# Retuned schedule constants, and a cap on the indirect row transfers under way in the expert scatter and gather

A Trainium2 kernel in raw Bass, reviewed for correctness before it was run.

## The reference

~~~python
import numpy as np
import jax
import jax.numpy as jnp
def _softmax(x, axis=-1):
    return jax.nn.softmax(x, axis=axis)
def _gelu(x):
    return jax.nn.gelu(x, approximate=True)
def _silu(x):
    return jax.nn.silu(x)
def _sigmoid(x):
    return jax.nn.sigmoid(x)
def _layernorm(x, axis=-1, eps=1e-05):
    m = jnp.mean(x, axis=axis, keepdims=True)
    v = jnp.var(x, axis=axis, keepdims=True)
    return (x - m) / jnp.sqrt(v + eps)
def _scatter_add(tgt, idx, src, axis=0):
    return tgt.at[idx].add(src)
def _segment_sum(src, seg, n):
    return jax.ops.segment_sum(src, seg, n)
kernel_name = 'mk_macaron_d2_jaxref_r8_16f5ef'
def setup_inputs(seed: int=0):
    np.random.seed(seed)
    _w = jnp.asarray
    def _L0_attn_setup():
        import jax, jax.numpy as jnp
        import numpy as np
        D_MODEL, D_STATE, EXPAND, D_CONV, HEADDIM = (128, 128, 2, 4, 64)
        D_INNER = EXPAND * D_MODEL
        NHEADS = D_INNER // HEADDIM
        NGROUPS = 1
        CONV_DIM = D_INNER + 2 * NGROUPS * D_STATE
        D_IN_PROJ = 2 * D_INNER + 2 * NGROUPS * D_STATE + NHEADS
        BATCH, SEQ = (2, 512)
        EPS = 1e-05
        def _mamba2(u, in_proj_w, conv_w, conv_b, dt_bias, A_log, Dp, norm_w, out_proj_w):
            b, l, _ = u.shape
            zxbcdt = u @ in_proj_w.T
            z, xBC, dt = jnp.split(zxbcdt, [D_INNER, D_INNER + CONV_DIM], axis=-1)
            xBC = jnp.transpose(xBC, (0, 2, 1))
            xBC = jax.lax.conv_general_dilated(xBC, conv_w[:, None, :], window_strides=(1,), padding=[(D_CONV - 1, 0)], feature_group_count=CONV_DIM, dimension_numbers=('NCH', 'OIH', 'NCH'))
            xBC = jax.nn.silu(jnp.transpose(xBC, (0, 2, 1)) + conv_b)
            x, Bm, Cm = jnp.split(xBC, [D_INNER, D_INNER + NGROUPS * D_STATE], axis=-1)
            dt = jax.nn.softplus(dt + dt_bias)
            A = -jnp.exp(A_log)
            xh = x.reshape(b, l, NHEADS, HEADDIM)
            dt_t, x_t = (jnp.moveaxis(dt, 1, 0), jnp.moveaxis(xh, 1, 0))
            B_t, C_t = (jnp.moveaxis(Bm, 1, 0), jnp.moveaxis(Cm, 1, 0))
            def step(h, inputs):
                dtk, xk, Bk, Ck = inputs
                decay = jnp.exp(dtk * A)
                h = h * decay[:, :, None, None] + dtk[:, :, None, None] * xk[..., None] * Bk[:, None, None, :]
                y = jnp.einsum('bhpn,bn->bhp', h, Ck)
                return (h, y)
            h0 = jnp.zeros((b, NHEADS, HEADDIM, D_STATE), u.dtype)
            _, ys = jax.lax.scan(step, h0, (dt_t, x_t, B_t, C_t))
            y = jnp.moveaxis(ys, 0, 1) + Dp[None, None, :, None] * xh
            y = y.reshape(b, l, D_INNER)
            y = y * jax.nn.silu(z)
            y = y * jax.lax.rsqrt(jnp.mean(y * y, axis=-1, keepdims=True) + EPS) * norm_w
            return y @ out_proj_w.T
        key = jax.random.key(seed)
        ks = jax.random.split(key, 6)
        sn = lambda k, shape, sc: jax.random.normal(k, shape, jnp.float32) * sc
        dt = jnp.linspace(0.001, 0.1, NHEADS)
        return {'x': sn(ks[0], (BATCH, SEQ, D_MODEL), 1.0), 'ln_w': jnp.ones((D_MODEL,), jnp.float32), 'ln_b': jnp.zeros((D_MODEL,), jnp.float32), 'in_proj_w': sn(ks[1], (D_IN_PROJ, D_MODEL), D_MODEL ** (-0.5)), 'conv_w': sn(ks[2], (CONV_DIM, D_CONV), D_CONV ** (-0.5)), 'conv_b': jnp.zeros((CONV_DIM,), jnp.float32), 'dt_bias': jnp.log(jnp.expm1(dt)).astype(jnp.float32), 'A_log': jnp.log(jnp.arange(1, NHEADS + 1, dtype=jnp.float32)), 'D': jnp.ones((NHEADS,), jnp.float32), 'norm_w': jnp.ones((D_INNER,), jnp.float32), 'out_proj_w': sn(ks[3], (D_MODEL, D_INNER), D_INNER ** (-0.5))}
    _L0_attn_in = _L0_attn_setup()
    def _L0_ffn_setup():
        import jax, jax.numpy as jnp
        import numpy as np
        key = jax.random.key(seed)
        ks = jax.random.split(key, 5)
        B, S, D_in, D_out, E, R = (4, 128, 128, 128, 8, 16)
        x = jax.random.normal(ks[0], (B, S, D_in), dtype=jnp.float32)
        weight = jax.random.normal(ks[1], (D_out, D_in), dtype=jnp.float32) / np.sqrt(D_in)
        gate_w = jax.random.normal(ks[2], (E, D_in), dtype=jnp.float32) / np.sqrt(D_in)
        lora_U = jax.random.normal(ks[3], (E, R, D_in), dtype=jnp.float32) / np.sqrt(D_in)
        lora_V = jax.random.normal(ks[4], (E, D_out, R), dtype=jnp.float32) / np.sqrt(R)
        return {'x': x, 'weight': weight, 'gate_w': gate_w, 'lora_U': lora_U, 'lora_V': lora_V}
    _L0_ffn_in = _L0_ffn_setup()
    def _L1_attn_setup():
        import jax, jax.numpy as jnp
        import numpy as np
        N_HEAD = 16
        key = jax.random.key(seed)
        ks = jax.random.split(key, 10)
        C = 128
        B, T = (4, 1024)
        s = 1.0 / np.sqrt(C)
        return {'x': jax.random.normal(ks[0], (B, T, C), dtype=jnp.float32), 'Wq': jax.random.normal(ks[1], (C, C), dtype=jnp.float32) * s, 'bq': jax.random.normal(ks[2], (C,), dtype=jnp.float32) * s, 'Wk': jax.random.normal(ks[3], (C, C), dtype=jnp.float32) * s, 'bk': jax.random.normal(ks[4], (C,), dtype=jnp.float32) * s, 'Wv': jax.random.normal(ks[5], (C, C), dtype=jnp.float32) * s, 'bv': jax.random.normal(ks[6], (C,), dtype=jnp.float32) * s, 'Wp': jax.random.normal(ks[7], (C, C), dtype=jnp.float32) * s, 'bp': jax.random.normal(ks[8], (C,), dtype=jnp.float32) * s}
    _L1_attn_in = _L1_attn_setup()
    def _L1_ffn_setup():
        import jax, jax.numpy as jnp
        import numpy as np
        HIDDEN_SIZE = 128
        NUM_EXPERTS = 8
        MOE_INTERMEDIATE_SIZE = 176
        NUM_EXPERTS_PER_TOK = 2
        SHARED_EXPERT_INTERMEDIATE_SIZE = 352
        B, T = (2, 128)
        W_SCALE = 0.02
        key = jax.random.key(seed)
        ks = jax.random.split(key, 8)
        H, E, I, SI = (HIDDEN_SIZE, NUM_EXPERTS, MOE_INTERMEDIATE_SIZE, SHARED_EXPERT_INTERMEDIATE_SIZE)
        return {'x': jax.random.normal(ks[0], (B, T, H), jnp.float32), 'gate_w': jax.random.normal(ks[1], (E, H), jnp.float32) * W_SCALE, 'experts_gate_up': jax.random.normal(ks[2], (E, 2 * I, H), jnp.float32) * W_SCALE, 'experts_down': jax.random.normal(ks[3], (E, H, I), jnp.float32) * W_SCALE, 'shared_gate_w': jax.random.normal(ks[4], (SI, H), jnp.float32) * W_SCALE, 'shared_up_w': jax.random.normal(ks[5], (SI, H), jnp.float32) * W_SCALE, 'shared_down_w': jax.random.normal(ks[6], (H, SI), jnp.float32) * W_SCALE, 'shared_expert_gate_w': jax.random.normal(ks[7], (1, H), jnp.float32) * W_SCALE}
    _L1_ffn_in = _L1_ffn_setup()
    _d = {'L0_attn_x': _L0_attn_in['x'], 'L0_attn_ln_w': _L0_attn_in['ln_w'], 'L0_attn_ln_b': _L0_attn_in['ln_b'], 'L0_attn_in_proj_w': _L0_attn_in['in_proj_w'], 'L0_attn_conv_w': _L0_attn_in['conv_w'], 'L0_attn_conv_b': _L0_attn_in['conv_b'], 'L0_attn_dt_bias': _L0_attn_in['dt_bias'], 'L0_attn_A_log': _L0_attn_in['A_log'], 'L0_attn_D': _L0_attn_in['D'], 'L0_attn_norm_w': _L0_attn_in['norm_w'], 'L0_attn_out_proj_w': _L0_attn_in['out_proj_w'], 'L0_ffn_weight': _L0_ffn_in['weight'], 'L0_ffn_gate_w': _L0_ffn_in['gate_w'], 'L0_ffn_lora_U': _L0_ffn_in['lora_U'], 'L0_ffn_lora_V': _L0_ffn_in['lora_V'], 'L1_attn_Wq': _L1_attn_in['Wq'], 'L1_attn_bq': _L1_attn_in['bq'], 'L1_attn_Wk': _L1_attn_in['Wk'], 'L1_attn_bk': _L1_attn_in['bk'], 'L1_attn_Wv': _L1_attn_in['Wv'], 'L1_attn_bv': _L1_attn_in['bv'], 'L1_attn_Wp': _L1_attn_in['Wp'], 'L1_attn_bp': _L1_attn_in['bp'], 'L1_ffn_gate_w': _L1_ffn_in['gate_w'], 'L1_ffn_experts_gate_up': _L1_ffn_in['experts_gate_up'], 'L1_ffn_experts_down': _L1_ffn_in['experts_down'], 'L1_ffn_shared_gate_w': _L1_ffn_in['shared_gate_w'], 'L1_ffn_shared_up_w': _L1_ffn_in['shared_up_w'], 'L1_ffn_shared_down_w': _L1_ffn_in['shared_down_w'], 'L1_ffn_shared_expert_gate_w': _L1_ffn_in['shared_expert_gate_w']}
    _x0 = _d['L0_attn_x']
    _d['L0_attn_x'] = jax.random.normal(jax.random.fold_in(jax.random.key(seed), 1), (2, 2048, 128), dtype=_x0.dtype)
    del _x0
    return _d
def reference(L0_attn_x, L0_attn_ln_w, L0_attn_ln_b, L0_attn_in_proj_w, L0_attn_conv_w, L0_attn_conv_b, L0_attn_dt_bias, L0_attn_A_log, L0_attn_D, L0_attn_norm_w, L0_attn_out_proj_w, L0_ffn_weight, L0_ffn_gate_w, L0_ffn_lora_U, L0_ffn_lora_V, L1_attn_Wq, L1_attn_bq, L1_attn_Wk, L1_attn_bk, L1_attn_Wv, L1_attn_bv, L1_attn_Wp, L1_attn_bp, L1_ffn_gate_w, L1_ffn_experts_gate_up, L1_ffn_experts_down, L1_ffn_shared_gate_w, L1_ffn_shared_up_w, L1_ffn_shared_down_w, L1_ffn_shared_expert_gate_w):
    def _L0_attn_ref(x, ln_w, ln_b, in_proj_w, conv_w, conv_b, dt_bias, A_log, D, norm_w, out_proj_w):
        import jax, jax.numpy as jnp
        import numpy as np
        D_MODEL, D_STATE, EXPAND, D_CONV, HEADDIM = (128, 128, 2, 4, 64)
        D_INNER = EXPAND * D_MODEL
        NHEADS = D_INNER // HEADDIM
        NGROUPS = 1
        CONV_DIM = D_INNER + 2 * NGROUPS * D_STATE
        D_IN_PROJ = 2 * D_INNER + 2 * NGROUPS * D_STATE + NHEADS
        BATCH, SEQ = (2, 512)
        EPS = 1e-05
        def _mamba2(u, in_proj_w, conv_w, conv_b, dt_bias, A_log, Dp, norm_w, out_proj_w):
            b, l, _ = u.shape
            zxbcdt = u @ in_proj_w.T
            z, xBC, dt = jnp.split(zxbcdt, [D_INNER, D_INNER + CONV_DIM], axis=-1)
            xBC = jnp.transpose(xBC, (0, 2, 1))
            xBC = jax.lax.conv_general_dilated(xBC, conv_w[:, None, :], window_strides=(1,), padding=[(D_CONV - 1, 0)], feature_group_count=CONV_DIM, dimension_numbers=('NCH', 'OIH', 'NCH'))
            xBC = jax.nn.silu(jnp.transpose(xBC, (0, 2, 1)) + conv_b)
            x, Bm, Cm = jnp.split(xBC, [D_INNER, D_INNER + NGROUPS * D_STATE], axis=-1)
            dt = jax.nn.softplus(dt + dt_bias)
            A = -jnp.exp(A_log)
            xh = x.reshape(b, l, NHEADS, HEADDIM)
            dt_t, x_t = (jnp.moveaxis(dt, 1, 0), jnp.moveaxis(xh, 1, 0))
            B_t, C_t = (jnp.moveaxis(Bm, 1, 0), jnp.moveaxis(Cm, 1, 0))
            def step(h, inputs):
                dtk, xk, Bk, Ck = inputs
                decay = jnp.exp(dtk * A)
                h = h * decay[:, :, None, None] + dtk[:, :, None, None] * xk[..., None] * Bk[:, None, None, :]
                y = jnp.einsum('bhpn,bn->bhp', h, Ck)
                return (h, y)
            h0 = jnp.zeros((b, NHEADS, HEADDIM, D_STATE), u.dtype)
            _, ys = jax.lax.scan(step, h0, (dt_t, x_t, B_t, C_t))
            y = jnp.moveaxis(ys, 0, 1) + Dp[None, None, :, None] * xh
            y = y.reshape(b, l, D_INNER)
            y = y * jax.nn.silu(z)
            y = y * jax.lax.rsqrt(jnp.mean(y * y, axis=-1, keepdims=True) + EPS) * norm_w
            return y @ out_proj_w.T
        mu = jnp.mean(x, -1, keepdims=True)
        var = jnp.mean((x - mu) ** 2, -1, keepdims=True)
        xn = (x - mu) * jax.lax.rsqrt(var + EPS) * ln_w + ln_b
        return x + _mamba2(xn, in_proj_w, conv_w, conv_b, dt_bias, A_log, D, norm_w, out_proj_w)
    def _L0_ffn_ref(x, weight, gate_w, lora_U, lora_V):
        import jax, jax.numpy as jnp
        import numpy as np
        scaling = 1.0 / lora_U.shape[1]
        B, S, D_in = x.shape
        xt = x.reshape(-1, D_in)
        gate = jax.nn.softmax(xt @ gate_w.T, axis=-1)
        base = xt @ weight.T
        t = jnp.einsum('nh,erh->ner', xt, lora_U)
        lora = jnp.einsum('ne,eor,ner->no', gate, lora_V, t)
        out = base + scaling * lora
        return out.reshape(B, S, -1)
    def _L1_attn_ref(x, Wq, bq, Wk, bk, Wv, bv, Wp, bp):
        import jax, jax.numpy as jnp
        import numpy as np
        N_HEAD = 16
        B, T, C = x.shape
        H = N_HEAD
        d = C // H
        def proj_heads(W, b):
            h = x @ W.T + b
            return h.reshape(B, T, H, d).transpose(0, 2, 1, 3)
        q = proj_heads(Wq, bq)
        k = proj_heads(Wk, bk)
        v = proj_heads(Wv, bv)
        q = jax.nn.softmax(q, axis=-1)
        k = jax.nn.softmax(k, axis=-1)
        k_sum = k.sum(axis=-2, keepdims=True)
        D_inv = 1.0 / (q * k_sum).sum(axis=-1, keepdims=True)
        context = jnp.einsum('bhnd,bhnv->bhdv', k, v)
        out = jnp.einsum('bhqd,bhdv->bhqv', q, context)
        out = out * D_inv + q
        out = out.transpose(0, 2, 1, 3).reshape(B, T, C)
        return out @ Wp.T + bp
    def _L1_ffn_ref(x, gate_w, experts_gate_up, experts_down, shared_gate_w, shared_up_w, shared_down_w, shared_expert_gate_w):
        import jax, jax.numpy as jnp
        import numpy as np
        HIDDEN_SIZE = 128
        NUM_EXPERTS = 8
        MOE_INTERMEDIATE_SIZE = 176
        NUM_EXPERTS_PER_TOK = 2
        SHARED_EXPERT_INTERMEDIATE_SIZE = 352
        B, T = (2, 128)
        W_SCALE = 0.02
        Bx, Tx, H = x.shape
        E = gate_w.shape[0]
        I = experts_down.shape[2]
        x_flat = x.reshape(Bx * Tx, H)
        logits = x_flat @ gate_w.T
        scores = jax.nn.softmax(logits, axis=-1)
        _, topk_ids = jax.lax.top_k(scores, NUM_EXPERTS_PER_TOK)
        in_topk = jax.nn.one_hot(topk_ids, E, dtype=x.dtype).sum(axis=1)
        w = scores * in_topk
        gu = jnp.einsum('nh,eih->nei', x_flat, experts_gate_up)
        g, u = (gu[..., :I], gu[..., I:])
        h = jax.nn.silu(g) * u
        expert_out = jnp.einsum('nei,ehi->neh', h, experts_down)
        out = jnp.einsum('neh,ne->nh', expert_out, w)
        shared = jax.nn.silu(x_flat @ shared_gate_w.T) * (x_flat @ shared_up_w.T) @ shared_down_w.T
        shared_weight = jax.nn.sigmoid(x_flat @ shared_expert_gate_w.T)
        out = out + shared_weight * shared
        return out.reshape(Bx, Tx, H)
    x = L0_attn_x
    x = x + 0.5 * _L0_ffn_ref(_layernorm(x, axis=-1), L0_ffn_weight, L0_ffn_gate_w, L0_ffn_lora_U, L0_ffn_lora_V)
    x = x + _L0_attn_ref(_layernorm(x, axis=-1), L0_attn_ln_w, L0_attn_ln_b, L0_attn_in_proj_w, L0_attn_conv_w, L0_attn_conv_b, L0_attn_dt_bias, L0_attn_A_log, L0_attn_D, L0_attn_norm_w, L0_attn_out_proj_w)
    x = x + 0.5 * _L0_ffn_ref(_layernorm(x, axis=-1), L0_ffn_weight, L0_ffn_gate_w, L0_ffn_lora_U, L0_ffn_lora_V)
    x = x + 0.5 * _L1_ffn_ref(_layernorm(x, axis=-1), L1_ffn_gate_w, L1_ffn_experts_gate_up, L1_ffn_experts_down, L1_ffn_shared_gate_w, L1_ffn_shared_up_w, L1_ffn_shared_down_w, L1_ffn_shared_expert_gate_w)
    x = x + _L1_attn_ref(_layernorm(x, axis=-1), L1_attn_Wq, L1_attn_bq, L1_attn_Wk, L1_attn_bk, L1_attn_Wv, L1_attn_bv, L1_attn_Wp, L1_attn_bp)
    x = x + 0.5 * _L1_ffn_ref(_layernorm(x, axis=-1), L1_ffn_gate_w, L1_ffn_experts_gate_up, L1_ffn_experts_down, L1_ffn_shared_gate_w, L1_ffn_shared_up_w, L1_ffn_shared_down_w, L1_ffn_shared_expert_gate_w)
    return x
_drawn_inputs = setup_inputs
def setup_inputs(seed=0):
    import zlib
    import numpy as np
    out = dict(_drawn_inputs(seed))
    spreads = {'L0_attn_ln_w': (1.0, 0.2),
     'L0_attn_ln_b': (0.0, 0.1),
     'L0_attn_conv_b': (0.0, 0.1),
     'L0_attn_D': (1.0, 0.6),
     'L0_attn_norm_w': (1.0, 0.2)}
    factors = {'L0_ffn_gate_w': 4.598,
     'L0_ffn_lora_U': 3.076,
     'L0_ffn_lora_V': 3.075,
     'L1_attn_bq': 8.0,
     'L1_attn_Wk': 4.376,
     'L1_attn_bk': 8.0,
     'L1_ffn_gate_w': 8.0,
     'L1_ffn_experts_gate_up': 8.0,
     'L1_ffn_experts_down': 8.0,
     'L1_ffn_shared_gate_w': 8.0,
     'L1_ffn_shared_up_w': 8.0,
     'L1_ffn_shared_down_w': 8.0,
     'L1_ffn_shared_expert_gate_w': 8.0}
    for name, (base, spread) in spreads.items():
        noise = np.random.default_rng([zlib.crc32(name.encode()), seed]).standard_normal(out[name].shape)
        drawn = base * np.exp(spread * noise) if base else spread * noise
        out[name] = jnp.asarray(drawn.astype(out[name].dtype))
    for name, factor in factors.items():
        out[name] = (out[name] * factor).astype(out[name].dtype)
    return out
~~~

## The kernel before

This version passed the check below.

Parts that the change does not touch are left out, as marked.

~~~python
from contextlib import ExitStack
from itertools import accumulate
import numpy as np
import concourse.bass as bass
import concourse.mybir as mybir
from concourse.alu_op_type import AluOpType as ALU
ACT = mybir.ActivationFunctionType
F32 = mybir.dt.float32
BF16 = mybir.dt.bfloat16
U32 = mybir.dt.uint32
I32 = mybir.dt.int32
AX = mybir.AxisListType
P = 128
BATCH, SEQ, DM = 2, 2048, 128
TILES_PER_BLOCK = 4
T4 = range(TILES_PER_BLOCK)
BT = TILES_PER_BLOCK * P
NBLK = BATCH * SEQ // BT
BLK_PER_BATCH = SEQ // BT
E0, RANK = 8, 16
UG = E0 * RANK + E0
HEADS, HDIM, DSTATE, DCONV = 4, 64, 128, 4
DINNER = HEADS * HDIM
XBC_CHUNKS = (DINNER + 2 * DSTATE) // P
CH_B, CH_C = DINNER // P, DINNER // P + 1
HALO = DCONV - 1
CHUNKS = 3
E1, IEXP, ISHARED = 8, 176, 352
TOPK = 2
IHALF = IEXP // 2
SCH = 3
SCW = -(-ISHARED // (2 * SCH)) * 2
GATES = E1 + 1
GB = 2
NGROUP = NBLK // GB
NT = GB * TILES_PER_BLOCK
MAXT = (TOPK * NT * P + E1 * (P - 1)) // P
PAIRS = -(-MAXT // 2)
ROUNDS = 2
ZERO_TILES = 8
ZERO_LOADS = -(-MAXT // ZERO_TILES)
AHEADS, ADIM = 16, 8
QKV = 3 * DM
VW = QKV + 1
ND = DM + AHEADS
FFN0_W = (P, DM, UG, DM)
PROJ_W = (XBC_CHUNKS * P, DINNER + HEADS, XBC_CHUNKS * DCONV, XBC_CHUNKS, 1, 1)
SCAN_W = (HEADS, HEADS, HEADS, DINNER // P, DINNER // P * DM, P, P)
GATES_W = (E1, GATES, E1 * E1, NT, MAXT, SCH * SCW, SCH * SCW, SCH * DM)
ATTN_W = (AHEADS, QKV, QKV, DM, DM)
EPS = 1e-5
ATANH = [2.0 / (2 * k + 1) for k in range(8)]
STEP = 26.1
MAMBA_AT = 15.9
CHUNK_AT = 29.6
GAP = 6.0
FINISH_AT = 11.7
AGAIN = 3.31
GATED_AT = 17.1
SORTED_AT = 10.8
PAIR_AT = 25.3
PACE = 3.36
COMBINED_AT = 15.0
KV_AT = 57.0
SECOND_AT = [189.0, 216.0, 233.0, 276.0, 297.0, 286.0, 372.0, 415.0]
GATED_AGAIN_AT = 40.6
FIRST = [STEP * b for b in range(NBLK)]
MAMBA = [t + MAMBA_AT for t in FIRST]
CHUNK = [[t + CHUNK_AT + GAP * j for j in T4] for t in MAMBA]
FINISH = [t[3] + FINISH_AT for t in CHUNK]
FFN0 = sorted([(FIRST[b], 0, b) for b in range(NBLK)] + [(FINISH[b] + AGAIN, 1, b) for b in range(NBLK)])
SECOND = [FIRST[7] + t for t in SECOND_AT]
GATED = [t + GATED_AT for t in FINISH] + [t + GATED_AGAIN_AT for t in SECOND]
SORTED = [GATED[GB * g + GB - 1] + SORTED_AT for g in range(ROUNDS * NGROUP)]
PAIR = [[SORTED[g] + PAIR_AT + PACE * k for k in range(PAIRS)] for g in range(ROUNDS * NGROUP)]
COMBINED = [PAIR[i // GB][-1] + COMBINED_AT + 10.0 * (i % GB) for i in range(ROUNDS * NBLK)]
KV = [COMBINED[b] + KV_AT for b in range(4)] + [max(COMBINED[b] + KV_AT, SECOND[b - 4] + 16.0) for b in range(4, NBLK)]
FFN0_AT = {(again, b): i for i, (_, again, b) in enumerate(FFN0)}
SEMAPHORES = """
x0 x1 x2 x3 x4 x5 x6 x7 w_ffn0 w_proj w_scan w_gates w_experts w_attn const a_exp
f0_var f0_rstd f0_shift f0_xn f0_turn f0_xT f0_ug f0_sub f0_exp f0_tg f0_tgT f0_tT f0_out f0_res
m_var m_rstd m_shift m_xn m_sum m_turn m_xT m_z m_silu_z m_dtraw m_neg m_spexp m_dta m_sums m_exps m_dtr
m_xbc m_tap m_halo_in m_halo_out m_conv m_cv m_seg m_tr m_G m_xt m_gm m_D m_decay m_xdt m_xds m_dx m_M m_S m_Y
m_state m_stateq m_y m_gated m_sq m_rrms m_gturn m_gT m_out m_res
g_var g_rstd g_shift g_xn g_turn g_xT g_logits g_sub g_sgexp g_exp g_any g_weight s_gate s_up s_silu s_h s_down s_res
r_before r_rank r_free r_slot r_expert zero0 zero1 scatter0 scatter1
sx0 sx1 sx2 sx3 e_tr e_xT e_gu e_silu e_h e_trh e_hT e_down e_y sy0 sy1 sy2 sy3 gather0 gather1 c_add store
k_var k_rstd k_shift k_xn k_turn k_xT k_qkv k_bias k_sub k_exp k_k k_q k_ctx k_ctxsum k_cm
o_turn o_qT o_bias o_num o_div o_addq o_turn2 o_oT o_proj o_res
dve pool
""".split()
WINDOW, COOLS, WARMS = 3.413, 0.57, 0.9
FILLED = 0.8
FILLER = 0.222
LATENCY, PE_LATENCY, TRANSFER, TABLE = 0.12, 0.25, 2.5, 1.3
LOADED = 200.0
class Signals:
    def __init__(self, sems):
        self.sems, self.times, self.step, self.began, self.now = sems, {n: [] for n in sems}, {}, 0.0, 0.0
        self.late, self.since, self.filled = LATENCY, 0.0, 0
    def up(self, name, by=1):
        self.step[name] = by
        self.times[name].append(self.now + (self.late if by == 1 else TRANSFER))
        return self.sems[name], by
    def when(self, name, value):
        if value < 1:
            return 0.0
        times, nth = self.times[name], -(-value // self.step.get(name, 1))
        return times[nth - 1] if nth <= len(times) else None
class Clock:
    def __init__(self):
        self.window, self.busy, self.speed = 0, 0.0, 0.5
    def run(self, begin, work):
        while True:
            last = (self.window + 1) * WINDOW
            if begin >= last:
                share = self.busy / WINDOW
                self.speed = 0.5 if share < (COOLS if self.speed == 1.0 else WARMS) else 1.0
                self.window, self.busy = self.window + 1, 0.0
                continue
            end = min(begin + work / self.speed, last)
            self.busy += end - begin
            work -= (end - begin) * self.speed
            begin = end
            if work < 1e-6:
                return end
class Waits:
    def __init__(self, engine, signals):
        self.engine, self.signals, self.seen = engine, signals, {}
    def wait_ge(self, name, value):
        if value > self.seen.get(name, 0):
            self.seen[name] = value
            assert self.signals.when(name, value) is not None or name == "const", (name, value)
            self.engine.wait_ge(self.signals.sems[name], value)
class Bank:
# ... lines 136 to 143 left out
class Banks:
# ... lines 145 to 147 left out
    def free(self, n, begin=0.0):
        freed = [self.signals.when(*k.freed) for k in self.banks]
        spans = [(freed[k:k + n], k) for k in range(9 - n)]
        return sorted((max(*span, begin), -k if n == 1 else k) for span, k in spans if None not in span)
    def take(self, key):
        self.held[key] = self.banks[-self.free(1, self.signals.since)[0][1]]
# ... lines 154 to 160 left out
def weave(engines, signals, banks):
    going = {name: [] for name in engines}
    for name, pieces in engines.items():
        before = {}
        for piece in pieces:
            course = Course(piece, before.get(piece.__name__))
            before[piece.__name__] = course
            going[name].append(course)
    free, tables, clock = dict.fromkeys(engines, 0.0), None, Clock()
    while any(going.values()):
        best = None
        for name, courses in going.items():
            for place, course in enumerate(courses):
                begin = course.ready(free[name], signals, banks)
                if begin is None:
                    continue
                begin += TABLE if course.table not in (None, tables) else 0.0
                if best is None or (begin, course.rank, place) < best[0]:
                    best = (begin, course.rank, place), name, course
        assert best, "no piece can go on: " + str([(c.piece.__name__, c.needs) for q in going.values() for c in q][:40])
        (begin, _, _), name, course = best
        tables = course.table or tables
        signals.since, signals.began, signals.late = free[name], begin, LATENCY
        free[name] = begin + course.cost
        if name == "tensor":
            clock.run(signals.since, 0.0)
            signals.filled = int(FILLED * (begin - signals.since) * clock.speed / FILLER)
            clock.run(signals.since, signals.filled * FILLER)
            signals.late, free[name] = PE_LATENCY, clock.run(begin, course.cost)
        signals.now = free[name]
        if not course.go_on():
            going[name].remove(course)
class Course:
    def __init__(self, piece, before):
        self.piece, self.before, self.done = piece, before, -1
        self.go_on()
    def go_on(self):
# ... lines 198 to 202 left out
        self.rank, self.cost, *needs = stage
        self.table = needs.pop(0) if needs and isinstance(needs[0], str) else None
        self.banks = [(1 if name == "bank" else 2, n) for name, n in needs if name in ("bank", "two")]
        self.needs = [need for need in needs if need[0] not in ("bank", "two")]
        self.known = 0.0
        return True
    def ready(self, free, signals, banks):
        if self.before and self.before.done <= self.done:
            return None
        while self.needs:
# ... lines 213 to 224 left out
def build(nc, d, out):
    with ExitStack() as ctx:
        def sb(name, shape, dt=F32):
            return ctx.enter_context(nc.sbuf_tensor(name, shape, dt))
# ... lines 229 to 232 left out
        S = Signals({name: ctx.enter_context(nc.semaphore(name)) for name in SEMAPHORES})
        xs = sb("xs", [P, NBLK * TILES_PER_BLOCK, DM])
        ones = sb("ones", [P, P])
        tri_b = sb("tri_b", [P, P], BF16)
        ones_b = sb("ones_b", [P, P], BF16)
        neghalf = sb("neghalf", [P, TILES_PER_BLOCK])
        def views(tile, *widths):
            ends = list(accumulate(widths))
# ... lines 241 to 258 left out
        banks = Banks(ctx.enter_context(nc.psum_tensor("psum", [P, 8, 512], F32)), S)
        LNW = 4 * 6 + 4 * 2 + 4 + 4 + 4
# ... lines 261 to 285 left out
        g_ln = ring("g_ln", [P, LNW])
        g_xn = ring("g_xn", [P, 4, DM], GB + 1)
        g_xT = ring("g_xT", [P, BT])
        g_g = ring("g_g", [P, 4, 4 * E1 + 4])
        g_s = ring("g_s", [P, 8, 4])
        s_sg = ring("s_sg", [P, SCH, BT])
        r_chosen = ring("r_chosen", [P, TOPK, NT * E1])
        r_score = ring("r_score", [P, TOPK, NT])
        r_any = ring("r_any", [P, (NT + 1) * E1], dt=BF16)
        r_slot = ring("r_slot", [P, TOPK, NT], dt=U32)
        r_expert = ring("r_expert", [P, MAXT], dt=I32)
        r_before = sb("r_before", [P, 2, (NT + 1) * E1], BF16)
        r_rank = sb("r_rank", [P, NT * E1])
        r_e = sb("r_e", [P, 4, E1])
        r_ee = sb("r_ee", [P, max(NT, E1, MAXT) * E1])
        r_st = sb("r_st", [P, 3, max(TOPK * NT, MAXT)])
        e_sx = ring("e_sx", [P, 2, DM], 4)
        e_xT = turned(e_sx)
        e_h = ring("e_h", [P, 2 * 2 * P])
        e_hT = e_h
        e_y = ring("e_y", [P, 2, DM], 4)
        c_y = ring("c_y", [P, TOPK, 4, DM])
        zero = c_y[1][:, :, :, :].rearrange("p k j c -> p (k j c)")
        k_ln = ring("k_ln", [P, LNW])
# ... lines 310 to 320 left out
        sorted_x = [nc.dram_tensor(f"sorted_x{i}", [MAXT * P, DM], F32, kind="Internal").ap() for i in range(2)]
        sorted_y = [nc.dram_tensor(f"sorted_y{i}", [MAXT * P, DM], F32, kind="Internal").ap() for i in range(2)]
# ... lines 323 to 327 left out
        def blk(b):
            return xs[:, b * TILES_PER_BLOCK:(b + 1) * TILES_PER_BLOCK, :]
        def heads(ap, h=HEADS):
            return ap.rearrange("p (h c) -> p h c", h=h)
# ... lines 332 to 341 left out
        def tensor_program(e, on):
            def keep_busy(bank):
                late = max(0.0, S.when(*bank.freed) - S.since)
                on.wait_ge("const", 3)
                for _ in range(int(S.filled - FILLED * late / FILLER)):
                    e.matmul(bank.tile[:, 0:P], ones[:, :], ones[:, :], start=True, stop=True)
                S.filled = 0
# ... lines 349 to 435 left out
            def chunk(b, j):
# ... lines 437 to 468 left out
                yield (t + 4.5, 1.26, ("bank", 1), ("m_M", k + 1), ("m_xdt", k + 1),
                       ("m_state", 0 if first and j == 0 else k))
                bank = banks.take(("m_Y", k))
                on.wait_ge(*bank.freed)
# ... lines 473 to 508 left out
            def gates(i):
                T, s = GATED[i], i % 2
                yield T + 4.0, 0.43, ("bank", 1), ("g_xn", i + 1)
                bank = banks.take(("g_x", i))
                on.wait_ge(*bank.freed)
                keep_busy(bank)
                on.wait_ge("g_xn", i + 1)
                transposes(bank, lambda j: g_xn[i % (GB + 1)][:, j, :]).then_inc(*S.up("g_turn"))
                bank.freed = ("g_xT", i + 1)
                yield (T + 5.5, 0.8, ("bank", 1), ("w_gates", 16), ("g_xT", i + 1), ("s_res", i - 1),
                       ("c_add", GB * (i // GB - 1)), ("r_rank", i // GB - 1))
                bank = banks.take(("g_logits", i))
                on.wait_ge(*bank.freed)
# ... lines 522 to 554 left out
            def sort(g):
                T = SORTED[g]
# ... lines 557 to 686 left out
        def vector_program(e, on):
# ... lines 688 to 710 left out
            def ffn0(i):
# ... lines 712 to 725 left out
                ug = banks.tile("f0_ug", i)[:, :, 0:2 * UG].rearrange("p k (j c) -> p k j c", c=UG)
# ... lines 727 to 748 left out
                e.scalar_tensor_tensor(x, banks.tile("f0_out", i)[:, :].rearrange("p (j c) -> p j c", c=DM), 0.5, x,
                                       ALU.mult, ALU.add).then_inc(*S.up("f0_res"))
                yield None
            def mamba(b):
# ... lines 753 to 767 left out
                for j in T4:
# ... lines 769 to 772 left out
                    e.tensor_tensor(dt3[:, 0, j, :], banks.tile("m_z", 4 * b + j)[:, DINNER:DINNER + HEADS], dt_bias[:, :],
# ... lines 774 to 818 left out
            def chunk(b, j):
# ... lines 820 to 827 left out
                e.tensor_tensor(gm, banks.tile("m_G", k)[:, 0:P], tri_incl[:, :], ALU.mult).then_inc(*S.up("m_gm"))
# ... lines 829 to 836 left out
                if first and j == 0:
                    on.wait_ge("m_stateq", carried(k))
                    e.tensor_copy(new[:, :], banks.tile("m_S", k)[:, 0:DINNER]).then_inc(*S.up("m_state"))
                else:
                    on.wait_ge("m_stateq", carried(k + 1))
                    e.tensor_tensor(new[:, :], state_q[:, :], banks.tile("m_S", k)[:, 0:DINNER],
                                    ALU.add).then_inc(*S.up("m_state"))
                yield t + 6.0, 1.27, ("m_Y", k + 1), ("m_dx", k + 1)
                ybank = banks.tile("m_Y", k)
# ... lines 846 to 856 left out
            def finish(b):
# ... lines 858 to 862 left out
                for j in T4:
                    last = e.scalar_tensor_tensor(x[:, j, :], banks.tile("m_out", b)[:, j * P:(j + 1) * P],
# ... lines 865 to 867 left out
            def gates(i):
# ... lines 869 to 875 left out
                else:
                    on.wait_ge("o_res", b + 1)
                on.wait_ge("g_xn", i - 1)
                variances(x, g_ln[s], "g_var")
                yield T + 2.8, 0.2, ("g_rstd", i + 1)
# ... lines 881 to 884 left out
                logits = banks.tile("g_logits", i)[:, 0:4 * GATES].rearrange("p (j e) -> p j e", e=GATES)
# ... lines 886 to 891 left out
                on.wait_ge("w_gates", 16)
                on.wait_ge("c_add", GB * (g - 1))
                for c in range(2):
                    on.wait_ge(f"gather{c}", 16 * 8 * (g - 1))
                on.wait_ge("r_rank", g - 1)
                on.wait_ge("g_exp", i - 1)
# ... lines 898 to 933 left out
                for c in range(SCH):
# ... lines 935 to 937 left out
                    e.tensor_tensor(s_sg[s][0:SCW, c, :], s_sg[s][0:SCW, c, :], banks.tile("s_up", SCH * i + c)[0:SCW, :],
# ... lines 939 to 942 left out
                for j in T4:
                    last = e.scalar_tensor_tensor(x[:, j, :], banks.tile("s_down", i)[:, j * P:(j + 1) * P], weight[:, j:j + 1],
# ... lines 945 to 947 left out
            def sort(g):
# ... lines 949 to 954 left out
                on.wait_ge("const", 8)
                on.wait_ge("g_any", GB * (g + 1))
                on.wait_ge("r_rank", g)
                own(e.tensor_copy(before[:, 0, E1:], r_any[n][:, 0:NT * E1]))
                settled()
                k, cur = 1, 0
                while k < NT:
                    w = k * E1
                    own(e.tensor_copy(before[:, 1 - cur, 0:w + E1], before[:, cur, 0:w + E1]))
                    v = e.tensor_tensor(before[:, 1 - cur, w + E1:], before[:, cur, w + E1:],
                                        before[:, cur, E1:(NT + 1) * E1 - w], ALU.add)
                    k, cur = 2 * k, 1 - cur
                    if k < NT:
                        own(v)
                        settled()
                v.then_inc(*S.up("r_before"))
                yield T + 3.0, 4.15, ("r_rank", g + 1), ("e_down", (g - 1) * PAIRS)
                bank = banks.tile("r_rank", g)
                on.wait_ge("r_rank", g + 1)
                own(e.tensor_copy(total, bank[:, NT * E1:(NT + 1) * E1]))
                settled()
                w = ee[:, 0:E1 * NT].rearrange("p (e m) -> p e m", e=E1)
                own(e.tensor_tensor(w, last_of(total, NT), among(tile_start[:, :], E1), ALU.is_gt))
                settled()
                own(e.tensor_reduce(tiles, w, AX.X, ALU.add))
# ... lines 980 to 988 left out
                e.tensor_tensor(rank[:, :].rearrange("p (j e) -> p j e", e=E1),
                                bank[:, 0:NT * E1].rearrange("p (j e) -> p j e", e=E1),
                                among(offs, NT), ALU.add).then_inc(*S.up("r_free"))
                on.wait_ge("r_free", g + 1)
                w3 = ee[:, 0:NT * E1]
                for k in range(TOPK):
                    own(e.tensor_tensor(w3, rank[:, :], r_chosen[n][:, k, :], ALU.mult))
                    settled()
                    own(e.tensor_reduce(st[:, 0, k * NT:(k + 1) * NT], w3.rearrange("p (j e) -> p j e", e=E1), AX.X, ALU.add))
                    settled()
                e.tensor_copy(r_slot[n][:, :, :], st[:, 0, 0:TOPK * NT].rearrange("p (k j) -> p k j",
                                                                              k=TOPK)).then_inc(*S.up("r_slot"))
                w4 = ee[:, 0:MAXT * E1].rearrange("p (i e) -> p i e", e=E1)
                own(e.tensor_tensor(w4, last_of(slot_tile[:, :], E1), among(tiles, MAXT), ALU.is_ge))
# ... lines 1003 to 1010 left out
            def experts(g, t):
# ... lines 1012 to 1016 left out
                e.tensor_tensor(h, h, banks.tile("e_gu", k)[:, 0:m, IEXP:2 * IEXP], ALU.mult).then_inc(*S.up("e_h"))
# ... lines 1018 to 1020 left out
                e.tensor_copy(e_y[k % 4][:, 0:m, :], banks.tile("e_y", k)[:, 0:m * P].rearrange("p (j c) -> p j c", c=DM)
                              ).then_inc(*S.up("e_y"))
                yield None
            def combine(i):
                T, b, x = COMBINED[i], i % NBLK, blk(i % NBLK)
                g, j0 = i // GB, (i % GB) * TILES_PER_BLOCK
                yield T + 12.0, 2.4, ("s_res", i + 1), (f"gather{i % 2}", 16 * 8 * (i // 2 + 1))
                on.wait_ge("s_res", i + 1)
                on.wait_ge(f"gather{i % 2}", 16 * 8 * (i // 2 + 1))
                for k in range(TOPK):
                    for j in T4:
                        last = e.scalar_tensor_tensor(x[:, j, :], c_y[i % 2][:, k, j, :], r_score[g % 2][:, k, j0 + j:j0 + j + 1],
                                                      x[:, j, :], ALU.mult, ALU.add)
                    if k == 0:
                        own(last)
                        settled()
                last.then_inc(*S.up("c_add"))
                yield None
            def attn_kv(b):
                T, s, x = KV[b], b % 2, blk(b)
                batch, nth = divmod(b, BLK_PER_BATCH)
                qkv, st = k_qkv[s], k_st
                yield T, 1.48, ("c_add", b + 1), ("k_xn", b - 1)
                on.wait_ge("c_add", b + 1)
                on.wait_ge("k_xn", b - 1)
                variances(x, k_ln[s], "k_var")
# ... lines 1047 to 1051 left out
                for j in T4:
                    yield T + 6.5 + 0.7 * j, 0.55, ("k_bias", 4 * b + j), ("k_qkv", 4 * b + j + 1)
                    on.wait_ge("k_qkv", 4 * b + j + 1)
                    e.tensor_tensor(qkv[:, j, 0:QKV], banks.tile("k_qkv", 4 * b + j)[:, 0:QKV], qkv_b[:, :],
                                    ALU.add).then_inc(*S.up("k_bias"))
                G = 2 * AHEADS
# ... lines 1058 to 1081 left out
                bank = banks.tile("k_ctx", b)
                on.wait_ge("k_ctx", b + 1)
                if nth == 0:
                    e.tensor_copy(ctx_t[:, :], bank[:, 0:DM + 1]).then_inc(*S.up("k_ctxsum"))
                else:
                    e.tensor_tensor(ctx_t[:, :], ctx_t[:, :], bank[:, 0:DM + 1], ALU.add).then_inc(*S.up("k_ctxsum"))
                if nth == BLK_PER_BATCH - 1:
# ... lines 1089 to 1095 left out
            def attn_out(b):
# ... lines 1097 to 1099 left out
                nd = banks.tile("o_num", b)[:, :, 0:2 * ND].rearrange("p k (j c) -> p k j c", c=ND)
# ... lines 1101 to 1112 left out
                e.tensor_tensor(x, banks.tile("o_proj", b)[:, :].rearrange("p (j c) -> p j c", c=DM), x,
# ... lines 1114 to 1122 left out
        def scalar_program(e, on):
# ... lines 1124 to 1131 left out
            def ffn0(i):
# ... lines 1133 to 1140 left out
                copy(f0_xT[s][:, :], banks.tile("f0_x", i)[:, :], "f0_xT")
# ... lines 1142 to 1147 left out
                copy(f0_tT[s][:, :], banks.tile("f0_tg", i)[:, :], "f0_tT")
                yield None
            def mamba(b):
# ... lines 1151 to 1163 left out
                e.activation(m_xT[s][:, :], banks.tile("m_x", b)[:, :], ACT.Identity, scale=ln_w[:, 0:1],
                             bias=ln_b[:, 0:1]).then_inc(*S.up("m_xT"))
                for j in T4:
# ... lines 1167 to 1169 left out
                    e.activation(g[:, j, :], banks.tile("m_z", 4 * b + j)[:, 0:DINNER], ACT.Silu).then_inc(*S.up("m_silu_z"))
                for c in range(XBC_CHUNKS):
# ... lines 1172 to 1174 left out
                    bank = banks.tile("m_xbc", k)
# ... lines 1176 to 1186 left out
                e.activation(ex[:, :, :], banks.tile("m_sums", b)[:, 0:12 * HEADS].rearrange("p (k n) -> p k n", k=3),
# ... lines 1188 to 1205 left out
            def conv(b, c):
                cv, k = m_cv[b % 2], 4 * b + c
                yield MAMBA[b] + (17.5 + 2.2 * c if c < 3 else 23.0), 0.63, "silu", ("m_conv", k + 1)
                on.wait_ge("m_conv", k + 1)
                e.activation(cv[:, c, :], cv[:, c, :], ACT.Silu).then_inc(*S.up("m_cv"))
                yield None
            def chunk(b, j):
# ... lines 1213 to 1217 left out
                copy(m_ch[k % CHUNKS][:, 0:3 * P], banks.tile("m_tr", k)[:, 0:3 * P], "m_xt")
                on.wait_ge("m_D", k + 1)
                e.activation(m_et[k % 2][:, :, :], banks.tile("m_D", k)[:, :].rearrange("p (h t) -> p h t", h=HEADS),
# ... lines 1221 to 1228 left out
            def finish(b):
                T, s = FINISH[b], b % 2
                for c in range(DINNER // P):
# ... lines 1232 to 1235 left out
                    e.activation(m_gT[s][:, c, :], banks.tile("m_gT", k)[:, :], ACT.Copy,
                                 scale=norm_w[:, c:c + 1]).then_inc(*S.up("m_gT"))
                yield None
            def gates(i):
                T, s, b = GATED[i], i % 2, i % NBLK
                g = i // GB
                before = (i - GB - 1) // GB
                yield (T + 3.0, 1.65, ("g_shift", i + 1), (f"scatter{before % 2}", 16 * 16 * (before // 2 + 1)),
                       ("g_turn", i - GB))
                on.wait_ge("g_shift", i + 1)
                on.wait_ge(f"scatter{before % 2}", 16 * 16 * (before // 2 + 1))
                on.wait_ge("g_turn", i - GB)
                normalise(g_xn[i % (GB + 1)], blk(b), g_ln[s], "g_xn")
                yield T + 4.7, 0.6, ("g_turn", i + 1), ("s_up", SCH * (i - 1))
                on.wait_ge("g_turn", i + 1)
                on.wait_ge("s_up", SCH * (i - 1))
                copy(g_xT[s][:, :], banks.tile("g_x", i)[:, :], "g_xT")
                yield T + 7.2, 0.29, "exp", ("g_sub", i + 1), ("s_res", i - 1)
                logits = banks.tile("g_logits", i)[:, 0:4 * GATES].rearrange("p (j e) -> p j e", e=GATES)
# ... lines 1255 to 1258 left out
                for c in range(SCH):
# ... lines 1260 to 1263 left out
                    e.activation(s_sg[s][0:SCW, c, :], banks.tile("s_gate", k)[0:SCW, :], ACT.Silu).then_inc(*S.up("s_silu"))
                yield None
            def experts(g, t):
# ... lines 1267 to 1270 left out
                copy(e_xT[k % 4][:, 0:m * P], banks.tile("e_x", k)[:, 0:m * P], "e_xT")
# ... lines 1272 to 1275 left out
                e.activation(h, banks.tile("e_gu", k)[:, 0:m, 0:IEXP], ACT.Silu).then_inc(*S.up("e_silu"))
                yield T + 9.7, 0.6, ("e_trh", k + 1)
                on.wait_ge("e_trh", k + 1)
                copy(e_hT[s][0:IHALF, 0:2 * m * P], banks.tile("e_hT", k)[0:IHALF, 0:2 * m * P], "e_hT")
                yield None
            def attn_kv(b):
# ... lines 1282 to 1288 left out
                copy(k_xT[s][:, :], banks.tile("k_x", b)[:, :], "k_xT")
# ... lines 1290 to 1294 left out
            def attn_out(b):
# ... lines 1296 to 1299 left out
                copy(o_qT[:, :], banks.tile("o_q", b)[:, :], "o_qT")
                yield T + 8.2, 0.6, ("o_turn2", b + 1)
                on.wait_ge("o_turn2", b + 1)
                copy(o_oT[0][:, :], banks.tile("o_o", b)[:, :], "o_oT")
# ... lines 1304 to 1318 left out
        def gpsimd_program(e, on):
# ... lines 1320 to 1328 left out
            def mamba(b):
# ... lines 1330 to 1336 left out
                for c in range(XBC_CHUNKS):
# ... lines 1338 to 1341 left out
                    if first:
                        e.memset(pre[:, 0:HALO], 0.0).then_inc(*S.up("m_halo_in"))
                    else:
                        e.tensor_copy(pre[:, 0:HALO], m_halo[(b + 1) % 2][:, c, :]).then_inc(*S.up("m_halo_in"))
                yield None
# ... lines 1347 to 1371 left out
                e.tensor_tensor(heads(x_dtr), xh, per_head(dtt[:, 10, hj]), ALU.mult).then_inc(*S.up("m_xds"))
                e.tensor_tensor(heads(x_d), xh, per_head(d_skip[:, :]), ALU.mult).then_inc(*S.up("m_dx"))
                if not (first and j == 0):
                    yield t + 4.2, 0.57, ("m_state", k), ("m_exps", b + 1)
                    on.wait_ge("m_state", k)
                    on.wait_ge("m_exps", b + 1)
                    e.tensor_tensor(heads(state_q[:, :]), heads(state[(k + 1) % 2][:, :]), per_head(ex[:, 2, hj]),
                                    ALU.mult).then_inc(*S.up("m_stateq"))
                yield t + 9.0, 0.69, ("m_y", k + 1), ("m_silu_z", k + 1)
                on.wait_ge("m_y", k + 1)
                on.wait_ge("m_silu_z", k + 1)
                e.tensor_tensor(g[:, j, :], ch[:, 8 * P:10 * P], g[:, j, :], ALU.mult).then_inc(*S.up("m_gated"))
                yield None
            def finish(b):
                T, rs = FINISH[b], m_rs[b % 2]
                yield T + 0.5, 1.29, ("m_sq", 4 * b + 4), ("m_res", b - 1)
                on.wait_ge("m_sq", 4 * b + 4)
                on.wait_ge("m_res", b - 1)
                e.tensor_scalar(rs[:, 1, :], rs[:, 0, :], 1.0 / DINNER, EPS, ALU.mult, ALU.add).then_inc(*S.up("pool"))
                on.wait_ge("pool", b + 1)
                e.tensor_tensor(rs[:, 2, :], rs[:, 1, :], neghalf[:, :], ALU.pow).then_inc(*S.up("m_rrms"))
                yield None
            def gates(i):
                yield GATED[i] + 2.0, 1.02, ("g_var", i + 1)
                on.wait_ge("g_var", i + 1)
                inverse_root(g_ln[i % 2], "g_rstd")
                yield None
            def scatter(g):
                T, n = SORTED[g], g % 2
                loaded = [16 * len([x for x in range((g - 1) * PAIRS) if x % 4 == k]) for k in range(4)]
                for m in range(GB):
                    for j in T4:
                        i, t = GB * g + m, m * TILES_PER_BLOCK + j
                        yield (T + 8.0 + 2.0 * t, 2.27, ("r_slot", g + 1), (f"zero{n}", 16 * ZERO_LOADS), ("g_xn", i + 1),
                               ("sx0", loaded[0]), ("sx1", loaded[1]), ("sx2", loaded[2]), ("sx3", loaded[3]))
                        on.wait_ge("r_slot", g + 1)
                        on.wait_ge("g_xn", i + 1)
                        on.wait_ge(f"zero{n}", 16 * ZERO_LOADS)
                        on.wait_ge("sx0", loaded[0])
                        on.wait_ge("sx1", loaded[1])
                        on.wait_ge("sx2", loaded[2])
                        on.wait_ge("sx3", loaded[3])
                        for k in range(TOPK):
                            e.indirect_dma_start(
                                out=sorted_x[n],
                                out_offset=bass.IndirectOffsetOnAxis(ap=r_slot[n][:, k, t:t + 1], axis=0),
                                in_=g_xn[i % (GB + 1)][:, j, :], in_offset=None).then_inc(*S.up(f"scatter{n}", 16))
                yield None
            def combine(i):
                T, g = COMBINED[i], i // GB
                n, j0 = g % 2, (i % GB) * TILES_PER_BLOCK
                stored = [16 * len([x for x in range((g + 1) * PAIRS) if x % 4 == k]) for k in range(4)]
                for j in T4:
                    yield (T + 2.0 * j, 2.22, ("sy0", stored[0]), ("sy1", stored[1]), ("sy2", stored[2]), ("sy3", stored[3]),
                           ("c_add", i - 1), ("zero0", 16 * ZERO_LOADS), ("zero1", 16 * ZERO_LOADS))
                    on.wait_ge("sy0", stored[0])
                    on.wait_ge("sy1", stored[1])
                    on.wait_ge("sy2", stored[2])
                    on.wait_ge("sy3", stored[3])
                    on.wait_ge("zero0", 16 * ZERO_LOADS)
                    on.wait_ge("zero1", 16 * ZERO_LOADS)
                    on.wait_ge("c_add", i - 1)
                    for k in range(TOPK):
                        e.indirect_dma_start(
                            out=c_y[i % 2][:, k, j, :], out_offset=None, in_=sorted_y[n],
                            in_offset=bass.IndirectOffsetOnAxis(ap=r_slot[n][:, k, j0 + j:j0 + j + 1], axis=0)
                        ).then_inc(*S.up(f"gather{i % 2}", 16))
                yield None
            def attn_kv(b):
                yield KV[b] + 2.0, 1.02, ("k_var", b + 1)
                on.wait_ge("k_var", b + 1)
                inverse_root(k_ln[b % 2], "k_rstd")
                yield None
            def attn_out(b):
                T, s, x = SECOND[b], b % 2, blk(b)
                yield T, 1.23, ("k_q", b + 1), ("w_attn", 16)
                on.wait_ge("k_q", b + 1)
                on.wait_ge("w_attn", 16)
                e.tensor_tensor(x, x, p_b[:, :].unsqueeze(1).broadcast_to([P, 4, DM]), ALU.add).then_inc(*S.up("o_bias"))
                yield T + 6.0, 1.23, ("o_div", b + 1)
                on.wait_ge("o_div", b + 1)
                e.tensor_tensor(o_o[0][:, :, :], o_o[0][:, :, :], a_q[b % BLK_PER_BATCH][:, :, :], ALU.add).then_inc(*S.up("o_addq"))
                yield None
            e.memset(neghalf[:, :], -0.5).then_inc(*S.up("const"))
            e.memset(zero, 0.0).then_inc(*S.up("const"))
            e.memset(ones[:, :], 1.0).then_inc(*S.up("const"))
            e.memset(ones_b[:, :], 1.0)
            for n in range(2):
                e.memset(r_any[n][:, NT * E1:], 0.0).then_inc(*S.up("const"))
                e.memset(k_qkv[n][:, :, QKV:VW], 1.0)
            e.memset(r_before[:, 0, 0:E1], 0.0).then_inc(*S.up("const"))
            e.memset(r_before[:, 1, 0:E1], 0.0).then_inc(*S.up("const"))
            def tri_cast():
                yield MAMBA[0] + 1.0, 0.55, ("w_scan", 16)
# ... lines 1466 to 1468 left out
            return ([tri_cast()] + [ffn0(i) for i in range(len(FFN0))] + [mamba(b) for b in range(NBLK)]
                  + [halo(b, c) for b in range(NBLK) for c in range(XBC_CHUNKS)]
                  + [chunk(b, j) for b in range(NBLK) for j in T4] + [finish(b) for b in range(NBLK)]
                  + [gates(i) for i in range(ROUNDS * NBLK)] + [scatter(g) for g in range(ROUNDS * NGROUP)]
                  + [combine(i) for i in range(ROUNDS * NBLK)]
                  + [attn_kv(b) for b in range(NBLK)] + [attn_out(b) for b in range(NBLK)])
        def sync_program(e, on):
            def issued(kilobytes):
                S.now += max(0.5, kilobytes / LOADED)
            def load_block(b):
                t = b * TILES_PER_BLOCK
                issued(256)
                e.dma_start(xs[:, t:t + TILES_PER_BLOCK, :], x_tiles[:, t:t + TILES_PER_BLOCK, :]).then_inc(*S.up(f"x{b}", 16))
            def load(name, tile, kilobytes):
                issued(kilobytes)
# ... lines 1484 to 1502 left out
            def experts(g, t):
                n, k, m = g % 2, g * PAIRS + t, pair_tiles(t)
                T = PAIR[g][t]
                yield T, 0.0, (f"scatter{n}", 16 * 16 * (g // 2 + 1)), ("e_gu", k - 3)
                on.wait_ge(f"scatter{n}", 16 * 16 * (g // 2 + 1))
                on.wait_ge("e_gu", k - 3)
                e.dma_start(e_sx[k % 4][:, 0:m, :], tiled(sorted_x[n], 2 * t, m)).then_inc(*S.up(f"sx{k % 4}", 16))
                yield T + 13.0, 0.0, ("e_y", k + 1), ("gather0", 16 * 8 * (g - 1)), ("gather1", 16 * 8 * (g - 1))
                on.wait_ge("e_y", k + 1)
                if g >= 2:
                    for c in range(2):
                        on.wait_ge(f"gather{c}", 16 * 8 * (g - 1))
                e.dma_start(tiled(sorted_y[n], 2 * t, m), e_y[k % 4][:, 0:m, :]).then_inc(*S.up(f"sy{k % 4}", 16))
                yield None
            def store(b):
                t = b * TILES_PER_BLOCK
                yield COMBINED[NBLK + b] + 15.0, 0.0, ("c_add", NBLK + b + 1)
                on.wait_ge("c_add", NBLK + b + 1)
                e.dma_start(out_tiles[:, t:t + TILES_PER_BLOCK, :], blk(b)).then_inc(*S.up("store", 16))
                yield None
            return ([experts(g, t) for g in range(ROUNDS * NGROUP) for t in range(PAIRS)] + [store(b) for b in range(NBLK)])
# ... lines 1524 to 1533 left out
def kernel(**inputs):
# ... lines 1535 to 1545 left out
    arrays = {
# ... lines 1547 to 1559 left out
        "w_gates": side_by_side(
            every_row(E1 - x1), np.concatenate([i["L1_ffn_gate_w"], i["L1_ffn_shared_expert_gate_w"]]).T,
            every_row(x1[None, :] < x1[:, None]), every_row(P * np.arange(NT)), every_row(np.arange(MAXT)),
            np.concatenate([i["L1_ffn_shared_gate_w"], pad]).T, np.concatenate([i["L1_ffn_shared_up_w"], pad]).T,
            shared_down.transpose(1, 0, 2)),
# ... lines 1565 to 1574 left out
    d = {k[3:]: nc.dram_tensor(k, v.shape, mybir.dt.from_np(v.dtype), kind="ExternalInput").ap()
         for k, v in arrays.items()}
    out = nc.dram_tensor("out", (BATCH * SEQ, DM), F32, kind="ExternalOutput").ap()
# ... lines 1578 to 1581 left out
~~~

## The change

The kernel orders every engine's instructions with a build-time timing model, and this version refits that model. The start and pace constants move, ordinary transfers are modelled at 2.2 and indirect row transfers at a separate `ROWS` of 1.4. The GpSimd programs for `scatter` and `combine` now let at most `UNDER_WAY` = 4 row transfers of one run be in flight before the next are issued. A gather also waits until the previous block's gathers have landed, so the modelled order matches the order in which the DMA engines serve the rows.

~~~diff
--- before.py
+++ after.py
@@ -50,21 +50,21 @@
 ATTN_W = (AHEADS, QKV, QKV, DM, DM)
 EPS = 1e-5
 ATANH = [2.0 / (2 * k + 1) for k in range(8)]
 STEP = 26.1
-MAMBA_AT = 15.9
+MAMBA_AT = 16.9
 CHUNK_AT = 29.6
 GAP = 6.0
 FINISH_AT = 11.7
-AGAIN = 3.31
+AGAIN = 3.36
 GATED_AT = 17.1
 SORTED_AT = 10.8
 PAIR_AT = 25.3
-PACE = 3.36
-COMBINED_AT = 15.0
-KV_AT = 57.0
-SECOND_AT = [189.0, 216.0, 233.0, 276.0, 297.0, 286.0, 372.0, 415.0]
-GATED_AGAIN_AT = 40.6
+PACE = 3.12
+COMBINED_AT = 14.9
+KV_AT = 73.0
+SECOND_AT = [189.0, 216.0, 233.0, 282.0, 336.0, 338.0, 462.0, 452.0]
+GATED_AGAIN_AT = 40.9
 FIRST = [STEP * b for b in range(NBLK)]
 MAMBA = [t + MAMBA_AT for t in FIRST]
 CHUNK = [[t + CHUNK_AT + GAP * j for j in T4] for t in MAMBA]
 FINISH = [t[3] + FINISH_AT for t in CHUNK]
@@ -91,17 +91,18 @@
 """.split()
 WINDOW, COOLS, WARMS = 3.413, 0.57, 0.9
 FILLED = 0.8
 FILLER = 0.222
-LATENCY, PE_LATENCY, TRANSFER, TABLE = 0.12, 0.25, 2.5, 1.3
+LATENCY, PE_LATENCY, TRANSFER, TABLE = 0.12, 0.25, 2.2, 1.3
+ROWS, UNDER_WAY = 1.4, 4
 LOADED = 200.0
 class Signals:
     def __init__(self, sems):
         self.sems, self.times, self.step, self.began, self.now = sems, {n: [] for n in sems}, {}, 0.0, 0.0
         self.late, self.since, self.filled = LATENCY, 0.0, 0
-    def up(self, name, by=1):
+    def up(self, name, by=1, late=None):
         self.step[name] = by
-        self.times[name].append(self.now + (self.late if by == 1 else TRANSFER))
+        self.times[name].append(self.now + (late or (self.late if by == 1 else TRANSFER)))
         return self.sems[name], by
     def when(self, name, value):
         if value < 1:
             return 0.0
@@ -1395,48 +1396,58 @@
                 yield GATED[i] + 2.0, 1.02, ("g_var", i + 1)
                 on.wait_ge("g_var", i + 1)
                 inverse_root(g_ln[i % 2], "g_rstd")
                 yield None
+            def moved_by(before, begun):
+                return 16 * (before + begun // UNDER_WAY * UNDER_WAY)
             def scatter(g):
                 T, n = SORTED[g], g % 2
                 loaded = [16 * len([x for x in range((g - 1) * PAIRS) if x % 4 == k]) for k in range(4)]
                 for m in range(GB):
                     for j in T4:
                         i, t = GB * g + m, m * TILES_PER_BLOCK + j
+                        moved = moved_by(g // 2 * TOPK * NT, TOPK * t)
                         yield (T + 8.0 + 2.0 * t, 2.27, ("r_slot", g + 1), (f"zero{n}", 16 * ZERO_LOADS), ("g_xn", i + 1),
-                               ("sx0", loaded[0]), ("sx1", loaded[1]), ("sx2", loaded[2]), ("sx3", loaded[3]))
+                               ("sx0", loaded[0]), ("sx1", loaded[1]), ("sx2", loaded[2]), ("sx3", loaded[3]),
+                               (f"scatter{n}", moved))
                         on.wait_ge("r_slot", g + 1)
                         on.wait_ge("g_xn", i + 1)
                         on.wait_ge(f"zero{n}", 16 * ZERO_LOADS)
                         on.wait_ge("sx0", loaded[0])
                         on.wait_ge("sx1", loaded[1])
                         on.wait_ge("sx2", loaded[2])
                         on.wait_ge("sx3", loaded[3])
+                        on.wait_ge(f"scatter{n}", moved)
                         for k in range(TOPK):
                             e.indirect_dma_start(
                                 out=sorted_x[n],
                                 out_offset=bass.IndirectOffsetOnAxis(ap=r_slot[n][:, k, t:t + 1], axis=0),
-                                in_=g_xn[i % (GB + 1)][:, j, :], in_offset=None).then_inc(*S.up(f"scatter{n}", 16))
+                                in_=g_xn[i % (GB + 1)][:, j, :], in_offset=None).then_inc(*S.up(f"scatter{n}", 16, ROWS))
                 yield None
             def combine(i):
                 T, g = COMBINED[i], i // GB
                 n, j0 = g % 2, (i % GB) * TILES_PER_BLOCK
+                other = moved_by((i + 1) // 2 * TOPK * TILES_PER_BLOCK, 0)
                 stored = [16 * len([x for x in range((g + 1) * PAIRS) if x % 4 == k]) for k in range(4)]
                 for j in T4:
+                    moved = moved_by(i // 2 * TOPK * TILES_PER_BLOCK, TOPK * j)
                     yield (T + 2.0 * j, 2.22, ("sy0", stored[0]), ("sy1", stored[1]), ("sy2", stored[2]), ("sy3", stored[3]),
-                           ("c_add", i - 1), ("zero0", 16 * ZERO_LOADS), ("zero1", 16 * ZERO_LOADS))
+                           ("c_add", i - 1), ("zero0", 16 * ZERO_LOADS), ("zero1", 16 * ZERO_LOADS), (f"gather{i % 2}", moved),
+                           (f"gather{(i + 1) % 2}", other))
                     on.wait_ge("sy0", stored[0])
                     on.wait_ge("sy1", stored[1])
                     on.wait_ge("sy2", stored[2])
                     on.wait_ge("sy3", stored[3])
                     on.wait_ge("zero0", 16 * ZERO_LOADS)
                     on.wait_ge("zero1", 16 * ZERO_LOADS)
                     on.wait_ge("c_add", i - 1)
+                    on.wait_ge(f"gather{i % 2}", moved)
+                    on.wait_ge(f"gather{(i + 1) % 2}", other)
                     for k in range(TOPK):
                         e.indirect_dma_start(
                             out=c_y[i % 2][:, k, j, :], out_offset=None, in_=sorted_y[n],
                             in_offset=bass.IndirectOffsetOnAxis(ap=r_slot[n][:, k, j0 + j:j0 + j + 1], axis=0)
-                        ).then_inc(*S.up(f"gather{i % 2}", 16))
+                        ).then_inc(*S.up(f"gather{i % 2}", 16, ROWS))
                 yield None
             def attn_kv(b):
                 yield KV[b] + 2.0, 1.02, ("k_var", b + 1)
                 on.wait_ge("k_var", b + 1)
~~~

## The check

The check is the build for the chip, then a run in the instruction-level simulator with its race detector on. The ways it can end:

A. it passes
B. a data race: two accesses to the same memory (SBUF, PSUM or DRAM) that nothing orders, a PSUM bank conflict among them
C. a semaphore race: a wait that different increments can meet, or an increment or clear that is not ordered with a wait and can change what the wait sees
D. deadlock or hang: instructions wait on each other for ever, whether the build finds the cycle, the simulator stops, or the run times out
E. NaN or inf turns up in an output or on the way
F. wrong values: finite, but they differ from the reference by more than the check allows
G. a read of memory that was never written or still holds another tile's data, or an access out of bounds
H. the build refuses the kernel: no space, an operand or instruction that the hardware rules do not allow, or a check of the builder such as low-precision accumulation
I. the chip stops the program with an error

## The review, before the run

The change adds waits and moves ranks. No shape, layout, dtype or arithmetic is edited, and no existing wait is removed.

**New scatter wait.** `NT` is 8 and `TOPK` is 2, so each group puts 16 transfers on `scatter{g%2}`.
- `moved_by(g // 2 * TOPK * NT, TOPK * t)` starts from 16 transfers for each earlier group of the same parity, which is the right count.
- `TOPK * t` is 0, 2, …, 14 and rounds down to 0, 0, 4, 4, 8, 8, 12, 12.
- At t = 2, 4 and 6 the threshold equals 16 times everything already issued on that semaphore. Only full completion can meet it.
- At odd t the value is already in `seen`, so no wait is emitted.
- At t = 0 it asks for the whole of group g-2, which the `sx` waits already imply.

The Trainium skill's DMA page warns that when several transfers share a semaphore, a partial count does not say which of them landed. No emitted threshold here is partial.

**New gather waits.** Each `combine(i)` issues 8 transfers on `gather{i%2}`.
- `moved` is 16·(8·(i//2) + {0, 0, 4, 4}). At j = 2 exactly four of this block are issued.
- `other` is 16·8·((i+1)//2). For i = 1 it is 128, all of `combine(0)`. For i = 2 it is 128 on `gather1`, all of `combine(1)`. For i = 0 it is 0.
- `combine(i+1)` cannot issue early, because its own `other` needs all of `combine(i)`. No later increment can satisfy the earlier wait.

**Other readers of these semaphores.**
- Vector waits for `16 * 8 * (i // 2 + 1)`, and `combine(i+2)` starts only after `c_add` reaches i+1.
- Sync waits for all of group g, and group g+2 scatters only after group g's loads through `sx0..3`.
- Scalar's wait in `gates(i)` uses `before = (i-3)//2`. The next scatter of that parity needs a later `g_xn`, so it follows that wait.

**Deadlock.** Both new thresholds are also in the `yield` needs. `wait_ge` asserts that the increment has been placed. The weave therefore gives one order in which each wait follows its producers; `const` is exempt, but its visible producers are memsets and a cast that needs only `w_scan`. The new waits depend only on transfers issued earlier by GpSimd, so they add no cycle.

**Python.** `S.up(name, 16, ROWS)` binds `late`. `late or (...)` keeps the old rule elsewhere. `moved` is set before its `yield`. Needs remain pairs.

**Reordering by constants.** `FFN0` is a sorted list and its indices matter.
- The second pass of block b moves from 26.1b + 78.51 to 26.1b + 79.56.
- `FIRST[b+3]` is 26.1b + 78.3 and `FIRST[b+4]` is 26.1b + 104.4, so the order is unchanged.
- `KV[3]` is about 340 and `SECOND[0]` is 371.7. `KV[7]` is about 481 and `SECOND[4]` is 518.7. Context sums still rank before their use.
- `SECOND_AT` is non-monotonic at blocks 6 and 7, but `before.done <= self.done` keeps pieces of one name in order. The earlier version was non-monotonic too.

**Buffers used again.**
- `c_y`: `c_add` ≥ i-1 precedes the gathers, and both zero loads are awaited.
- `g_xn`, three deep: guarded by scatter and `g_turn`.
- `r_slot`, `r_score`, `r_chosen`: vector waits in `gates` for `c_add` and both gathers.
- `r_expert`: `e_down` at `(g-1) * PAIRS`.
- `sorted_x`: the `sx` counts. `sorted_y`: the gather counts before a store.
- `e_sx`: `e_gu` at k-3.

PSUM banks are awaited through `on.wait_ge(*bank.freed)` in the visible `take` sites, whichever bank the new order chooses.

**Numerics.** The arithmetic is unchanged.

**Least trust.** The moved ranks deserve it, above all `KV_AT` and `SECOND_AT`. They change how `attn_kv`, `attn_out` and the second gates interleave, and part of the guards on `a_q`, `k_st` and `o_qT` is not visible. A hazard once hidden by order could surface there, or bank allocation could get stuck. The visible code consistently uses explicit counts, even on one engine.

Chances: A 0.88, B 0.04, C 0.02, D 0.02, E 0.005, F 0.01, G 0.01, H 0.01, I 0.005.

Forecast: A

## The result

The version passed the check. It also gave the right result on a Trainium2 chip.

## Which parts matter

Each of these was run through the same check:

- the change without its part at lines 1405 to 1414 (from `yield (T + 8.0 + 2.0 * t, 2.27, ("r_slot", g + 1), (f"zero{n}", 16 * Z`) of the kernel before: passed the check
- the change without its part at lines 1434 to 1438 (from `for k in range(TOPK):`) of the kernel before: passed the check

## Why

The change adds waits and moves ranks. Its diff removes no wait call and edits no operand or arithmetic of an instruction, so every wait call of the passing kernel is still made. The instruction order and the PSUM banks, which the model chooses, may move.

**Scatter into `sorted_x`.** The reader is the load in sync's `experts`. It waits with `on.wait_ge(f"scatter{n}", 16 * 16 * (g // 2 + 1))`, which asks for all 16 transfers of every group of that parity up to g. The next scatter of that parity waits for the `sx` counts of those loads. The added `on.wait_ge(f"scatter{n}", moved)` only limits how many transfers are out. The run without the part starting at scatter's `yield`, which holds that need and that wait, also passed. In this check, therefore, the cap does not carry the scatter's correctness.

**Counts.** `begun` is 0, 2, …, 14 over t = 0 to 7, and `moved_by` rounds it down to 0, 0, 4, 4, 8, 8, 12, 12. At t = 2, 4 and 6 the threshold equals everything issued so far on that semaphore. At odd t, `seen` suppresses the wait. No emitted threshold is a partial count.
- With `TOPK * (t + 1)`, t = 1 would ask for four transfers with two issued. Nothing later could place the rest, and the weave's `assert best` would fail (not run).
- With `UNDER_WAY` at 3, t = 2 would ask for 48 while four transfers could reach 64. Different increments could then meet the wait, although the loads would still wait for the full count (not run).

**Gather into `c_y`.** The vector engine waits with `on.wait_ge(f"gather{i % 2}", 16 * 8 * (i // 2 + 1))` before reading, and `combine(i + 2)`, the next use of that half, waits for `c_add` at i + 1. `other` is 0, 128, 128, 256 for i = 0 to 3, exactly what `combine(i - 1)` has brought its semaphore to. With `(i + 2) // 2` in its place, `combine(0)` would wait for `combine(1)`, which cannot run ahead of it (not run).

The run without the part at lines 1434 to 1438 passed. That part covers the `ROWS` argument on the gather. The two inserted gather waits stand directly before its first line, and the description does not settle whether they went with it.

**Deadlock.** Each new threshold is both a need in the `yield` and a real wait. `wait_ge` asserts that the increments have already been placed, `const` excepted. The emitted programs therefore have one order in which every wait made through it, those on `const` apart, finds its producers behind it. In code order, the new waits follow GpSimd's own earlier transfers, so they close no cycle.

**Model.** `late or (self.late if by == 1 else TRANSFER)` alters only times recorded in `S.times`. Together with the ranks, these choose the instruction order, PSUM banks and filler matmuls, while semaphore steps stay as they were. The visible `take` sites wait on `bank.freed`, so at those sites a different bank choice is still ordered.

**Constants.** `FFN0` is indexed by its sorted order. The second pass of block b moves from 26.1b + 78.51 to 26.1b + 79.56, between `FIRST[b+3]` at 26.1b + 78.3 and `FIRST[b+4]` at 26.1b + 104.4. The sequence is unchanged.

**Not settled.** No run isolates the constants or surely isolates the gather waits. The hidden guards in `attn_kv` and `attn_out` are vouched for by the passing runs and the chip's right result, not by code shown. Nothing shown says whether the version is faster.

## On a chip

The version gave the right result on a Trainium2 chip, so the question that a simulator pass leaves about real completion order is answered for what that result covers. The Trainium skill's DMA page says the engines of one transfer finish independently and only the full count means the data has landed; by the code, the full-count waits respect this. Nothing shown measures other timings, or the modelled 1.4 and 2.2 against the chip.

## The review in hindsight

The forecast was right. Two steps decided it: "The change adds waits and moves ranks", with "no existing wait is removed", and the count showing that at t = 2, 4 and 6 the threshold equals everything already issued. The deadlock argument was also sound, since it tied the new thresholds to the needs in the `yield` and to the assertion in `wait_ge`.

One step is weaker than it reads. "Context sums still rank before their use" compares ranks, but the weave compares `(begin, course.rank, place)`, so rank only decides between equal begin times. Safety there rests on the semaphore waits, part of which lie in lines left out, and the review did say those guards were not visible. The run without scatter's new wait shows that the cap is not load-bearing in this check, and the review's remark that the t = 0 threshold is already implied by the `sx` waits covers one of its thresholds.

## What to carry to other kernels

When a change throttles transfers that share a semaphore, compute each emitted threshold against the number issued so far. The DMA page of the Trainium skill says only the full count tells that the data has landed. Find the consumer's own full-count wait as well: here the check passed with scatter's added wait left out, so for this check that wait was a pacing device; no run on a chip without it is shown. When timing constants in a self-scheduling kernel move, check that every wait is tied to increments already placed and that any index derived from sorted times keeps its sequence.
